# A change to a kernel

A Trainium2 kernel in raw Bass. Each change is traced through the code before it is run; then its result is given, and at the end why.

## The inputs

From the reference program:

~~~python
kernel_name = 'mk_seq_postln_d1_jaxref_r4_feef26'
_drawn_inputs = setup_inputs
def setup_inputs(seed: int=0):
    np.random.seed(seed)
    _w = jnp.asarray
    def _L0_attn_setup():
        import jax, jax.numpy as jnp
        import numpy as np
        B, N, C = (8, 1024, 256)
        key = jax.random.key(seed)
        k1, k2, k3 = jax.random.split(key, 3)
        x = jax.random.normal(k1, (B, N, C), dtype=jnp.float32)
        w_qkv = jax.random.normal(k2, (3 * C, C), dtype=jnp.float32) * C ** (-0.5)
        w_conv1 = jax.random.normal(k3, (C,), dtype=jnp.float32) * C ** (-0.5)
        return {'x': x, 'w_qkv': w_qkv, 'w_conv1': w_conv1}
    _L0_attn_in = _L0_attn_setup()
    def _L0_ffn_setup():
        import jax, jax.numpy as jnp
        import numpy as np
        D = 256
        H = 192
        E = 8
        K = 2
        NS = 2
        ROUTE_SCALE = 1.0
        def _gated_mlp(x, w1, w2):
            h = x @ w1.T
            y, g = jnp.split(h, 2, axis=-1)
            return y * jax.nn.silu(g) @ w2.T
        key = jax.random.key(seed)
        ks = jax.random.split(key, 6)
        s = 0.02
        return {'x': jax.random.normal(ks[0], (2, 256, D), jnp.float32), 'gate_w': jax.random.normal(ks[1], (E, D), jnp.float32) * s, 'W1': jax.random.normal(ks[2], (E, 2 * H, D), jnp.float32) * s, 'W2': jax.random.normal(ks[3], (E, D, H), jnp.float32) * s, 'Ws1': jax.random.normal(ks[4], (2 * NS * H, D), jnp.float32) * s, 'Ws2': jax.random.normal(ks[5], (D, NS * H), jnp.float32) * s}
    _L0_ffn_in = _L0_ffn_setup()
    _d = {'L0_attn_x': _L0_attn_in['x'], 'L0_attn_w_qkv': _L0_attn_in['w_qkv'], 'L0_attn_w_conv1': _L0_attn_in['w_conv1'], 'L0_ffn_gate_w': _L0_ffn_in['gate_w'], 'L0_ffn_W1': _L0_ffn_in['W1'], 'L0_ffn_W2': _L0_ffn_in['W2'], 'L0_ffn_Ws1': _L0_ffn_in['Ws1'], 'L0_ffn_Ws2': _L0_ffn_in['Ws2']}
    _x0 = _d['L0_attn_x']
    _d['L0_attn_x'] = jax.random.normal(jax.random.fold_in(jax.random.key(seed), 1), (2, 2048, 256), dtype=_x0.dtype)
    del _x0
    return _d
def setup_inputs(seed=0):
    import zlib
    import numpy as np
    out = dict(_drawn_inputs(seed))
    spreads = {}
    factors = {'L0_ffn_gate_w': 8.0,
     'L0_ffn_W1': 8.0,
     'L0_ffn_W2': 8.0,
     'L0_ffn_Ws1': 2.875,
     'L0_ffn_Ws2': 2.794}
    for name, (base, spread) in spreads.items():
        noise = np.random.default_rng([zlib.crc32(name.encode()), seed]).standard_normal(out[name].shape)
        drawn = base * np.exp(spread * noise) if base else spread * noise
        out[name] = jnp.asarray(drawn.astype(out[name].dtype))
    for name, factor in factors.items():
        out[name] = (out[name] * factor).astype(out[name].dtype)
    return out
~~~

## The kernel

This version passes the check below. Parts that the changes do not touch are left out, as marked.

~~~python
from contextlib import ExitStack
import numpy as np
import concourse.bass as bass
import concourse.mybir as mybir
F32 = mybir.dt.float32
F32R = mybir.dt.float32r
I32 = mybir.dt.int32
BF16 = mybir.dt.bfloat16
ALU = mybir.AluOpType
ACT = mybir.ActivationFunctionType
AX = mybir.AxisListType
RMAX = bass.bass_isa.ReduceOp.max
RADD = bass.bass_isa.ReduceOp.add
P = 128
B, N, C = 2, 2048, 256
TB = N // P
NT = B * TB
KC = C // P
E, K, H = 8, 2, 192
F = 2 * H
HS = 384
MC = HS // P
G = 4
GT = G * P
NG = NT // G
NP = NG // 2
EPS = 1e-5
SCALE = float(C) ** -0.5
CAP = B * N + P
BLOCKS = (K * B * N + E * (P - 1)) // P
NBK = -(-BLOCKS // 4) * 4
PAIRS = NBK // 2
IDLE = NBK - K * B * N // P
ROWS = E * CAP + IDLE * P
CX = C + 2 + E
DUMMY = K * B * N
# ... lines 37 to 42 stand in the diff
    with ExitStack() as ctx:
        def sb(name, shape, dt=F32):
            return ctx.enter_context(nc.sbuf_tensor(name, shape, dt))
        def sem(name):
            return ctx.enter_context(nc.semaphore(name))
        def pair(name):
            return [sem(f"{name}_even"), sem(f"{name}_odd")]
        xs = sb("xs", [P, NT, C])
        w1hi, w1lo = (sb(f"w1{n}", [P, E, KC, F], F32R) for n in ("hi", "lo"))
# ... lines 52 to 58 left out
        mix = sb("mix", [P, 4, GT])
        stage = sb("stage", [P, 2, 3072])
        ones = sb("ones", [P, P])
        ident = sb("ident", [P, P])
# ... lines 63 to 72 left out
        mv = sb("mv", [P, NT, 2])
# ... lines 74 to 82 left out
        rough = sb("rough", [P, NT])
        half = sb("half", [P, G])
# ... lines 85 to 89 left out
        place = sb("place", [P, NBK], I32)
# ... lines 91 to 95 left out
        begin = sb("begin", [P, E])
# ... lines 97 to 105 left out
        ln2t = sb("ln2t", [P, 5, NT])
        ebase = sb("ebase", [P, E])
        jota = sb("jota", [P, NBK])
# ... lines 109 to 119 stand in the diff
        bank = ctx.enter_context(nc.psum_tensor("bank", [P, 8, 512], F32))
        banks = [bank[:, n] for n in range(8)]
        wq = mix[:, 0, :].rearrange("p (k c) -> p k c", k=KC)
        wv = mix[:, 1, :].rearrange("p (k c) -> p k c", k=KC)
        wkt = mix[:, 2, :].rearrange("p (k c) -> p k c", k=KC)
        sg = [mix[:, n, :] for n in range(2)]
        prod = [mix[:, 2 + n, :] for n in range(2)]
        first = x2[0][:, 0, 0:C]
        wide = [x2[n][:, 1, 0:C] for n in range(B)]
# ... lines 129 to 132 left out
        work = stage[:].rearrange("p h f -> p (h f)")
        xq = [work[:, n * 4 * CX:(n + 1) * 4 * CX].rearrange("p (b c) -> p b c", b=4) for n in range(2)]
        at_sg = 2 * 4 * CX
        at_prod = at_sg + 2 * 2 * H
        at_y = at_prod + 2 * 4 * P
        bsg = [work[:, at_sg + n * 2 * H:at_sg + (n + 1) * 2 * H].rearrange("p (b f) -> p b f", b=2) for n in range(2)]
        bprod = [work[:, at_prod + n * 4 * P:at_prod + (n + 1) * 4 * P].rearrange("p (b f) -> p b f", b=2)
# ... lines 140 to 144 left out
        by = [work[:, at_y + n * 2 * C:at_y + (n + 1) * 2 * C] for n in range(4)]
        xthif, xtlof = (w[:].rearrange("p k t -> p (k t)") for w in (xthi, xtlo))
        hthif, htlof = (w[:].rearrange("p m t -> p (m t)") for w in (hthi, htlo))
        bxhi, bxlo = ([w[:, n * 2 * C:(n + 1) * 2 * C] for n in range(2)] for w in (xthif, xtlof))
        bhhi = [hthif[:, n * 4 * P:(n + 1) * 4 * P].rearrange("p (b k t) -> p b k t", b=2, k=2) for n in range(2)]
        bhlo = [htlof[:, n * 2 * P:(n + 1) * 2 * P].rearrange("p (b t) -> p b t", b=2) for n in range(2)]
        ln2 = [ln2t[:, n] for n in range(5)]
        tokf = tok[:].rearrange("p b t -> p (b t)")
        bank_x, bank_h = banks[0:2], [bank[:, 2 + 2 * n:4 + 2 * n] for n in range(2)]
# ... lines 154 to 157 left out
        s_whi, s_wlo, s_ghi, s_glo = sem("weights_hi"), sem("weights_lo"), sem("gate_hi"), sem("gate_lo")
        s_mem, s_zero, s_set = sem("cleared"), sem("padding_cleared"), sem("constants")
        s_pad = sem("padding_written")
# ... lines 161 to 169 left out
        s_pos, s_slot, s_sc = sem("positions"), sem("slots"), pair("scattered")
# ... lines 171 to 174 left out
        s_hhi, s_ht = sem("hidden_hi"), sem("hidden")
        s_z = [sem(f"shared_psum{u}") for u in range(2)]
        s_zev = [sem(f"shared_added{u}") for u in range(2)]
        s_tb, s_tbl, s_pack = sem("table_steps"), sem("block_table"), sem("experts_packed")
        s_ends = sem("ends_of_regions")
        s_same, s_row, s_to = sem("second_choices"), sem("block_rows"), sem("block_places")
        s_ld = [sem(f"rows_loaded{n}") for n in range(4)]
        s_bxp, s_bxhi, s_bx = sem("rows_t_psum"), sem("rows_t_hi"), sem("rows_t")
        s_bh, s_bsg, s_bpr = sem("expert_hidden"), sem("expert_silu"), sem("expert_product")
        s_bhp, s_bhhi, s_bht = sem("expert_ht_psum"), sem("expert_ht_hi"), sem("expert_ht")
        s_by, s_byev = sem("expert_out"), sem("expert_row")
        s_st = [sem(f"rows_stored{n}") for n in range(4)]
        s_below, s_tanh, s_weight = sem("logits_below"), sem("tanh"), sem("row_weights")
# ... lines 188 to 193 stand in the diff
        block = ctx.enter_context(nc.Block())
        DVE = ["g_row", "g", "max", "rcp", "col", "lmax", "mrow", "neg", "prcp", "s_row", "s"]
# ... lines 196 to 205 left out
        DOTS = ([("agent", 0, t) for t in range(TB)] + [("agent", 1, t) for t in range(EARLY)]
                + [("logit", 0, t) for t in range(TB)] + [("agent", 1, t) for t in range(EARLY, TB)]
                + [("logit", 1, t) for t in range(TB)])
# ... lines 209 to 211 left out
        def hidden(g, m):
            return MC * g + m
# ... lines 214 to 227 stand in the diff
                    + [w[:, 4 * n:4 * n + 4].rearrange("p e c -> p (e c)") for w in (b, r) for n in range(2)])
        HI = parts(ws1hi, ws2hi, w1hi, w2hi, w2rhi)
        LO = parts(ws1lo, ws2lo, w1lo, w2lo, w2rlo)
        PIECES = len(HI)
        DMAS = [1, 1, 2, 2, 2, 2, 1, 1, 2, 2]
        RAW = [ring[n % 3][:, 0:HI[n].shape[1]] for n in range(PIECES)]
        @block.sync
        def _(sp):
            def load_x(q):
                b, t = q * G // TB, q * G % TB
                sp.dma_start(xs[:, q * G:(q + 1) * G, :],
                             x[b].rearrange("(p j) c -> p j c", j=TB)[:, t:t + G, :]).then_inc(s_x[q], 16)
# ... lines 240 to 261 left out
            for n in range(2):
                room_for(6 + n)
                sp.dma_start(RAW[6 + n].rearrange("p (e c) -> p e c", e=4),
                             w2_t[4 * n:4 * n + 4, 0:P].rearrange("e p c -> p e c")).then_inc(s_raw[6 + n], 16)
            for n in range(2):
                room_for(8 + n)
                for h in range(2):
                    sp.dma_start(RAW[8 + n][h * HR:(h + 1) * HR].rearrange("p (e c) -> p e c", e=4),
                                 w2_t[4 * n:4 * n + 4, P:H].rearrange("e p c -> p e c")).then_inc(s_raw[8 + n], 16)
# ... lines 271 to 291 stand in the diff
        @block.gpsimd
        def _(pool):
            pool.memset(ones[:], 1.0).then_inc(s_mem, 1)
            pool.memset(ident[:], 0.0)
            pool.memset(epst[:], EPS)
# ... lines 297 to 299 left out
            pool.memset(half[:], -0.5)
            pool.memset(tri, 1.0)
            pool.memset(clear[:, 0:C], 0.0)
            pool.memset(clear[:, C:CX], float(OUTS)).then_inc(s_mem, 1)
            pool.wait_ge(s_mem, 2)
# ... lines 305 to 353 left out
            for q in range(NG):
                pool.wait_ge(s_slot, q + 1)
                for t in range(G):
                    for k in range(K):
                        pool.indirect_dma_start(
                            rows_in[0:E * CAP, :], bass.IndirectOffsetOnAxis(slot[:, q * G + t, k:k + 1], 0),
# ... lines 360 to 385 stand in the diff
                act.wait_ge(s_raw[n], 16 * DMAS[n])
                act.activation(HI[n], RAW[n], ACT.Copy).then_inc(s_whi, 1)
# ... lines 388 to 400 left out
            def statistics(g):
                tiles = slice(g * G, (g + 1) * G)
                act.wait_ge(s_add, (g + 1) * G)
                act.activation(nmean[:, tiles], rowsum[:, tiles], ACT.Copy, scale=-1.0 / C).then_inc(s_nm, 1)
                act.wait_ge(s_nm, g + 1)
                for t in range(g * G, (g + 1) * G):
                    if t >= 2:
                        act.wait_ge(s_sq, t - 1)
                    act.activation(squares[:, t % 2], xs[:, t, :], ACT.Square, bias=nmean[:, t:t + 1],
                                   accum_out=square[:, t:t + 1]).then_inc(s_sq, 1)
# ... lines 411 to 426 left out
            def normalise(g):
                act.wait_ge(s_rs, 2 * g + 2)
                if g >= 2:
                    act.wait_ge(s_sc[g % 2], 16 * K * G * (g // 2))
                    act.wait_ge(s_zev[1], g - 1)
                for t in range(G):
                    tile = g * G + t
                    ins = act.activation(x2[g % 2][:, t, 0:C], xs[:, tile, :], ACT.Identity,
                                         bias=minus[:, tile:tile + 1], scale=rstd[:, tile:tile + 1])
                ins.then_inc(s_x2, 1)
            def rows_hi(g):
                for k in range(KC):
                    act.wait_ge(s_xtp, KC * g + k + 1)
                    act.activation(xthi[:, k, :], banks[k][:], ACT.Copy).then_inc(s_xhi, 1)
            def silu(g, m):
                act.wait_ge(s_h, hidden(g, m) + 1)
                act.activation(sg[buf(g, m)], banks[5 + 2 * buf(g, m)][:], ACT.Silu).then_inc(s_sg, 1)
# ... lines 444 to 449 stand in the diff
            statistics(1)
            high(9)
            act.preload_act_table(ACT.Silu)
            for g in range(NG):
# ... lines 454 to 456 left out
                if g + 1 < NG:
                    normalise(g + 1)
                hidden_hi(g, 1)
                silu(g, 2)
# ... lines 461 to 466 stand in the diff
                if g == 1:
                    act.wait_ge(s_pe[1], pe_at("value"))
# ... lines 469 to 480 stand in the diff
                if (j := at(-1)) is not None:
                    act.wait_ge(s_bhp, j + 1)
                    act.activation(bhhi[j % 2].rearrange("p b k t -> p (b k t)"), bank_t, ACT.Copy).then_inc(s_bhhi, 1)
                if (j := at(0)) is not None and j % 2 == 0:
                    act.wait_ge(s_below, j // 2 + 1)
                    act.activation(tanh[:], below[:], ACT.Tanh, scale=0.5).then_inc(s_tanh, 1)
                if (j := at(-2)) is not None:
                    act.wait_ge(s_by, j + 1)
                    if j >= 4:
                        act.wait_ge(s_st[j % 4], 32 * (j // 4))
                    act.wait_ge(s_weight, j // 2 + 1)
                    for b in range(2):
                        at_w = 2 * (j % 2) + b
# ... lines 494 to 511 stand in the diff
            pe.wait_ge(s_a, 1)
            for k in range(KC):
                mm = pe.matmul(banks[0][:, 0:C], first[:, k * P:(k + 1) * P], wq[:, k, :],
                               start=(k == 0), stop=(k == KC - 1))
            mm.then_inc(s_apsum, 1)
            def weighted_sum(bank, b, tiles, kind=None):
                for t in tiles:
# ... lines 519 to 521 left out
                    mm = pe.matmul(bank[q, 0:C], padded[:, b, t, :], xs[:, b * TB + t, :], start=(t < 4),
                                   stop=(t >= TB - 4))
                return mm
            def rows_to_columns(at, rows):
                for k in range(KC):
                    mm = pe.matmul(at[:, k * P:(k + 1) * P], rows[:, k * P:(k + 1) * P], ones[:], start=True, stop=True)
                return mm
            def with_matrix(row, spread, matrix):
                for k in range(KC):
                    mm = pe.matmul(row, spread[:, k * P:(k + 1) * P], matrix[:, k, :], start=(k == 0), stop=(k == KC - 1))
# ... lines 532 to 580 left out
            def transposes(g):
                pe.wait_ge(s_x2, g + 1)
                for k in range(KC):
                    for t in range(G):
                        mm = pe.transpose(banks[k][:, t * P:(t + 1) * P], x2[g % 2][:, t, k * P:(k + 1) * P], ident[:])
                    mm.then_inc(s_xtp, 1)
# ... lines 587 to 617 left out
            def second_layer(g, t, chunks):
                bank = banks[4 + 2 * buf(g, 1) + t // 2]
                for m in chunks:
                    steps = [(hthi, ws2hi), (htlo, ws2hi), (hthi, ws2lo)]
                    for a, (ht, w) in enumerate(steps):
                        mm = pe.matmul(bank[:, (t % 2) * C:(t % 2 + 1) * C], ht[:, m, t * P:(t + 1) * P],
# ... lines 624 to 626 left out
            def group(g):
                logits_of(g)
                first_layer(g, 0)
                if g == 1:
                    token_sums(1)
                first_layer(g, 1)
                places(g)
                if g == 1:
                    spread_token_sums(1, banks[3][:, C:2 * C])
                first_layer(g, 2)
                if g == 1:
                    value(1, banks[3][:, 0:C])
                pe.wait_ge(s_ht, hidden(g, 0) + 1)
                pe.wait_ge(s_pr, hidden(g, 1) + 1)
                for t in range(G):
# ... lines 642 to 647 stand in the diff
                if g == 0:
                    token_max(1)
                pe.wait_ge(s_ht, hidden(g, 2) + 1)
# ... lines 651 to 679 stand in the diff
                        e = ids[2 * j + b]
                        for a, (bx, w, k) in enumerate(steps):
                            mm = pe.matmul(bank_h[j % 2][:, b, 0:F], bx[j % 2][:, (2 * b + k) * P:(2 * b + k + 1) * P],
                                           w[:, bass.ds(e, 1), k, :], start=(a == 0), stop=(a == len(steps) - 1))
                    mm.then_inc(s_bh, 1)
                if (j := at(-1)) is not None:
                    pe.wait_ge(s_bpr, j + 1)
                    if j >= 1:
                        pe.wait_ge(s_bht, j)
                    for b in range(2):
                        for k in range(2):
                            mm = pe.transpose(bank_t[:, (2 * b + k) * P:(2 * b + k + 1) * P],
                                              bprod[j % 2][:, b, k * P:(k + 1) * P], ident[:])
                    mm.then_inc(s_bhp, 1)
                if (j := at(-2)) is not None:
                    pe.wait_ge(s_bht, j + 1)
                    if j >= 1:
                        pe.wait_ge(s_byev, j)
                    for b in range(2):
                        e = ids.pop(2 * j + b)
                        first, second = bhhi[j % 2][:, b, 0, :], bhhi[j % 2][:, b, 1, :]
                        steps = [(first, w2hi), (bhlo[j % 2][:, b, :], w2hi), (first, w2lo), (second, w2rhi),
                                 (second, w2rlo)]
                        for a, (ht, w) in enumerate(steps):
                            mm = pe.matmul(bank_y[:, b * C:(b + 1) * C], ht, w[:, bass.ds(e, 1), :],
                                           start=(a == 0), stop=(a == len(steps) - 1))
                    mm.then_inc(s_by, 1)
            pairs(step)
        @block.vector
        def _(vec):
# ... lines 710 to 853 left out
            def slots(g):
                vec.wait_ge(s_pos, g + 1)
                vec.tensor_tensor(slotf[:], banks[2][:, 64:64 + G * E].rearrange("p (t e) -> p t e", t=G),
                                  begin[:].unsqueeze(1).broadcast_to([P, G, E]), ALU.add).then_inc(s_place, 1)
                vec.wait_ge(s_place, g + 1)
                for k in range(K):
                    ins = vec.tensor_tensor(sel[:, k], sel[:, k], slotf[:], ALU.mult)
                ins.then_inc(s_tmp, 1)
                vec.tensor_tensor(begin[:], begin[:], banks[2][:, 64 + G * E:64 + (G + 1) * E], ALU.add)
                vec.wait_ge(s_tmp, g + 1)
                for k in range(K):
                    with nc.allow_low_precision(reason="row numbers below 2**24: exact"):
                        ins = vec.tensor_reduce(slot[:, g * G:(g + 1) * G, k:k + 1], sel[:, k], AX.X, ALU.add)
                ins.then_inc(s_slot, 1)
            steps = [0]
            def table(ins):
# ... lines 870 to 906 stand in the diff
                                  ALU.mult).then_inc(s_pr, 1)
            def hidden_lo(g, m):
                vec.wait_ge(s_hhi, hidden(g, m) + 1)
                vec.tensor_tensor(htlo[:, m, :], prod[buf(g, m)], hthi[:, m, :].bitcast(F32),
                                  ALU.subtract).then_inc(s_ht, 1)
            def add_routed_input(g, u):
                bank = banks[4 + 2 * buf(g, 1) + u]
# ... lines 914 to 919 stand in the diff
                product(g, 0)
                if g + 1 < NG:
                    inverse_std(g + 1)
                if g == 0:
                    token_logits(1, range(4, 10))
                hidden_lo(g, 0)
                product(g, 1)
                if g == 0:
                    token_logits(1, range(10, TB))
                    lane_max(1)
                if g == 1:
                    value_row(1)
# ... lines 932 to 937 stand in the diff
                product(g, 2)
                if after < NG:
                    layer_norm(after, range(2, G))
                hidden_lo(g, 2)
                if g + 1 < NG:
                    rows_lo(g + 1)
# ... lines 944 to 951 stand in the diff
            for g in range(NG):
                group(g)
            def destinations(q):
                quad = slice(4 * q, 4 * q + 4)
                rows = xq[q % 2]
                same = second[:, q % 2].unsqueeze(2)
                vec.tensor_tensor(same, rows[:, :, C + 1:C + 2], bexpf[:, quad].unsqueeze(2),
                                  ALU.is_equal).then_inc(s_same, 1)
                vec.tensor_tensor(below[:], rows[:, :, C + 2:CX], rows[:, :, C + 2:C + 3].broadcast_to([P, 4, E]),
                                  ALU.subtract).then_inc(s_below, 1)
# ... lines 962 to 966 left out
            def weights(q):
                low, exp = exps[:, 0], exps[:, 1]
                vec.wait_ge(s_tanh, q + 1)
                vec.tensor_scalar(low, tanh[:], -1.0, 1.0, ALU.mult, ALU.add).then_inc(s_soft[0], 1)
                vec.wait_ge(s_soft[0], q + 1)
                vec.reciprocal(low, low).then_inc(s_soft[1], 1)
                vec.wait_ge(s_soft[1], q + 1)
                vec.scalar_tensor_tensor(exp, tanh[:], 1.0, low, ALU.add, ALU.mult).then_inc(s_soft[2], 1)
                vec.wait_ge(s_soft[2], q + 1)
                vec.tensor_reduce(share[:, 0], exp, AX.X, ALU.add).then_inc(s_soft[3], 1)
                vec.scalar_tensor_tensor(second[:, q % 2], exp[:, :, 1], -1.0, second[:, q % 2], ALU.add,
                                         ALU.mult).then_inc(s_soft[4], 1)
                vec.wait_ge(s_soft[3], q + 1)
                vec.reciprocal(share[:, 1], share[:, 0]).then_inc(s_soft[5], 1)
# ... lines 981 to 990 stand in the diff
                    vec.wait_ge(s_bsg, j + 1)
                    vec.tensor_tensor(bprod[j % 2][:, :, 0:H], bank_h[j % 2][:, :, 0:H], bsg[j % 2], ALU.mult).then_inc(s_bpr, 1)
                    if j % 2:
                        weights(j // 2)
                if (j := at(-1)) is not None:
                    split = bank_t.rearrange("p (b k t) -> p b k t", b=2, k=2)
                    vec.wait_ge(s_bhhi, j + 1)
# ... lines 998 to 1022 stand in the diff
                vec.wait_ge(s_n[2], q + 1)
                vec.tensor_scalar(work, work, -0.5, 1.5, ALU.mult, ALU.add).then_inc(s_n[3], 1)
                vec.wait_ge(s_n[3], q + 1)
# ... lines 1026 to 1033 stand in the diff
    from concourse.bass_utils import run_bass_kernel_spmd
    def laid(a, *axes):
        return np.ascontiguousarray(np.transpose(inputs[a], axes) if axes else inputs[a])
    nc = bacc.Bacc("TRN2", target_bir_lowering=False, num_devices=1)
    arrays = {
# ... lines 1039 to 1041 left out
        "w_conv": np.ascontiguousarray(np.reshape(inputs["L0_attn_w_conv1"], (KC, P)).T),
# ... lines 1043 to 1053 left out
~~~

## The check

Each version is built for the chip and then run in the instruction-level simulator with its race detector on. The run must end, and the outputs must be finite and agree with the reference within bounds. A version can fail by a data race, a semaphore race, a deadlock, NaN or inf, wrong values, a read of memory that it has not written, or a refusal by the build. The simulator fills memory that was never written with NaN and refuses most reads of bytes that still belong to an earlier tile.

## Change 1, to the kernel above

~~~diff
--- before.py
+++ after.py
@@ -37,6 +37,13 @@
 OUTS = DUMMY + NBK * P
 HR = H - P
 RING = 1536
+FULL = 24
+FULL_AFTER = 4
+CLOSED = 5
+CLOSED_PAIRS = -(-((K * CLOSED * GT + E * (P - 1)) // P) // 2)
+HIDDEN = 2
+COMBINE = CLOSED_PAIRS + 7
+assert FULL * P <= K * FULL_AFTER * GT - E * (P - 1) and FULL % 4 == 0
 def post_norm_layer(nc, x, w_qkv, w_kv_t, w_conv, gate_t, w1_t, w2_t, ws1_t, ws2_t, out):
     rows_in = nc.dram_tensor("rows_in", [ROWS, CX], F32, kind="Internal").ap()
     rows_out = nc.dram_tensor("rows_out", [OUTS, C], F32, kind="Internal").ap()
@@ -109,11 +116,18 @@
         thr = sb("thr", [P, NT])
         te = sb("te", [P, 2, NBK])
         tc = sb("tc", [P, 6, E])
+        taken = sb("taken", [P, E])
+        closed = sb("closed", [P, E])
+        ends = sb("ends", [P, 2, E])
+        lens = sb("lens", [P, 2, E])
+        upto = sb("upto", [P, 2, E])
+        unit = sb("unit", [P, 2 * E])
+        base = sb("base", [P, 2 * E + 1])
+        jump = sb("jump", [P, 2 * E])
         clear = sb("clear", [P, CX])
         eota = sb("eota", [P, E])
         zrow = sb("zrow", [1, E], I32)
         brow = sb("brow", [1, NBK], I32)
-        bexp = sb("bexp", [1, NBK], I32)
         bexpf = sb("bexpf", [P, NBK])
         pack = sb("pack", [1, NBK // 4])
         packed = sb("packed", [1, NBK // 4], I32)
@@ -188,6 +202,7 @@
         s_soft = [sem(f"row_{n}") for n in ("denominators", "reciprocals", "exps", "sums", "shares", "seconds")]
         s_got = [sem(f"results_added{q}") for q in range(NG)]
         s_bst, s_var, s_std = sem("ln2_sums"), sem("ln2_stats"), sem("ln2_std")
+        s_vare, s_rough = sem("ln2_var_eps"), sem("ln2_rough")
         s_n = [sem(f"ln2_newton{n}") for n in range(5)]
         s_shift = sem("ln2_shift")
         s_fin, s_out, s_tick = sem("ln2_ready"), sem("out_stored"), sem("wait_taken")
@@ -214,14 +229,8 @@
         def buf(g, m):
             return hidden(g, m) % 2
         def pairs(step):
-            for j in range(-1, PAIRS + 2):
-                step(lambda d, j=j: j + d if 0 <= j + d < PAIRS else None)
-        def pad_regions(eng, experts):
-            eng.wait_ge(s_mem, 2)
-            eng.wait_ge(s_ends, 1)
-            for e in experts:
-                r = eng.value_load(zrow[0:1, e:e + 1], min_val=0, max_val=ROWS - P)
-                eng.dma_start(rows_in[bass.ds(r, P), :], clear[:]).then_inc(s_pad, 16)
+            for j in range(PAIRS + 2):
+                step(j, lambda d, j=j: j + d if 0 <= j + d < PAIRS else None)
         def parts(s1, s2, a, b, r):
             return ([s1[:].rearrange("p k f -> p (k f)"), s2[:].rearrange("p m c -> p (m c)")]
                     + [a[:, 2 * n:2 * n + 2].rearrange("p e k f -> p (e k f)") for n in range(4)]
@@ -271,21 +280,33 @@
             sp.wait_ge(s_mem, 2)
             for n in range(IDLE):
                 sp.dma_start(rows_in[E * CAP + n * P:E * CAP + (n + 1) * P, :], clear[:]).then_inc(s_pad, 16)
-            pad_regions(sp, range(0, E // 2))
-            for n in range(2):
-                sp.wait_ge(s_sc[n], 16 * K * G * NP)
-            sp.wait_ge(s_pad, 16 * (IDLE + E))
-            sp.wait_ge(s_tbl, 1)
-            sp.wait_ge(s_wlo, PIECES)
-            for j in range(PAIRS):
+            def load_rows(j):
                 if j >= 4:
                     sp.wait_ge(s_bxp, j - 3)
                     sp.wait_ge(s_to, (j - 4) // 2 + 1)
                 for b in (2 * j, 2 * j + 1):
                     r = sp.value_load(brow[0:1, b:b + 1], min_val=0, max_val=ROWS - P)
                     sp.dma_start(xq[j // 2 % 2][:, b % 4], rows_in[bass.ds(r, P), :]).then_inc(s_ld[j % 4], 16)
+            sp.wait_ge(s_wlo, PIECES)
+            for n in range(2):
+                sp.wait_ge(s_sc[n], 16 * K * G * (FULL_AFTER // 2))
+            sp.wait_ge(s_tbl, 1)
+            for j in range(4):
+                load_rows(j)
+            sp.wait_ge(s_ends, 1)
+            for e in range(E):
+                r = sp.value_load(zrow[0:1, e:e + 1], min_val=0, max_val=ROWS - P)
+                sp.dma_start(rows_in[bass.ds(r, P), :], clear[:]).then_inc(s_pad, 16)
+            for j in range(4, FULL // 2):
+                load_rows(j)
+            for n in range(2):
+                sp.wait_ge(s_sc[n], 16 * K * G * NP)
+            sp.wait_ge(s_pad, 16 * (IDLE + E))
+            sp.wait_ge(s_tbl, 2)
+            for j in range(FULL // 2, PAIRS):
+                load_rows(j)
             for q in range(NG):
-                sp.wait_ge(s_fin, q + 1)
+                sp.wait_ge(s_fin, 2 * q + 2)
                 sp.dma_start(out[q * G // TB].rearrange("(p j) c -> p j c", j=TB)[:, q * G % TB:q * G % TB + G, :],
                              xs[:, q * G:(q + 1) * G, :]).then_inc(s_out, 16)
             sp.wait_ge(s_out, 16 * NG)
@@ -360,26 +381,46 @@
                             x2[q % 2][:, t, :], None).then_inc(s_sc[q % 2], 16)
                 if q + 2 < NG:
                     rough_rstd(q + 2)
-            pool.wait_ge(s_tbl, 1)
-            for q in range(NBK // 4):
-                pool.wait_ge(s_to, q + 1)
-                for j in (2 * q, 2 * q + 1):
-                    pool.wait_ge(s_byev, j + 1)
-                    for b in range(2):
-                        pool.indirect_dma_start(
-                            rows_out[:, :], bass.IndirectOffsetOnAxis(place[:, 2 * j + b:2 * j + b + 1], 0),
-                            by[j % 4][:, b * C:(b + 1) * C], None).then_inc(s_st[j % 4], 16)
+            results = rows_out[0:DUMMY].rearrange("(k b p j) c -> k b p j c", k=K, b=B, p=P)
+            def add_results(q, k):
+                if k:
+                    pool.wait_ge(s_got[q], 16)
+                pool.dma_start(xs[:, q * G:(q + 1) * G, :], results[k, q * G // TB][:, q * G % TB:q * G % TB + G],
+                               accum_op=ALU.add).then_inc(s_got[q], 16)
+            def rough_rstd2(q):
+                tiles = slice(q * G, (q + 1) * G)
+                pool.wait_ge(s_var, 2 * q + 2)
+                pool.tensor_scalar(ln2[0][:, tiles], mv[:, tiles, 1], EPS, None, ALU.add).then_inc(s_vare, 1)
+                pool.wait_ge(s_vare, q + 1)
+                pool.tensor_tensor(ln2[1][:, tiles], ln2[0][:, tiles], half[:], ALU.pow).then_inc(s_rough, 1)
+            ADDS = [(0, 0), (1, 0), (0, 1)]
+            for q in range(2, CLOSED):
+                ADDS += [(q, 0), (q - 1, 1)]
+            ADDS += [(CLOSED - 1, 1)]
+            for j in range(PAIRS):
+                if j % 2 == 0:
+                    pool.wait_ge(s_to, j // 2 + 1)
+                if (q := j - COMBINE) % 2 == 0 and 0 <= q // 2 < HIDDEN:
+                    rough_rstd2(q // 2)
+                pool.wait_ge(s_byev, j + 1)
+                for b in range(2):
+                    pool.indirect_dma_start(
+                        rows_out[:, :], bass.IndirectOffsetOnAxis(place[:, 2 * j + b:2 * j + b + 1], 0),
+                        by[j % 4][:, b * C:(b + 1) * C], None).then_inc(s_st[j % 4], 16)
+                if j == CLOSED_PAIRS:
+                    for n in range(4):
+                        pool.wait_ge(s_st[n], 32 * (CLOSED_PAIRS // 4))
+                    for u in range(2):
+                        pool.wait_ge(s_zev[u], CLOSED)
+                if 0 <= j - CLOSED_PAIRS < len(ADDS):
+                    add_results(*ADDS[j - CLOSED_PAIRS])
             for n in range(4):
                 pool.wait_ge(s_st[n], 32 * (PAIRS // 4))
             for u in range(2):
                 pool.wait_ge(s_zev[u], NG)
-            results = rows_out[0:DUMMY].rearrange("(k b p j) c -> k b p j c", k=K, b=B, p=P)
             for k in range(K):
-                for q in range(NG):
-                    if k:
-                        pool.wait_ge(s_got[q], 16)
-                    pool.dma_start(xs[:, q * G:(q + 1) * G, :], results[k, q * G // TB][:, q * G % TB:q * G % TB + G],
-                                   accum_op=ALU.add).then_inc(s_got[q], 16)
+                for q in range(CLOSED, NG):
+                    add_results(q, k)
         @block.scalar
         def _(act):
             def high(n):
@@ -444,6 +485,9 @@
             def hidden_hi(g, m):
                 act.wait_ge(s_pr, hidden(g, m) + 1)
                 act.activation(hthi[:, m, :], prod[buf(g, m)], ACT.Copy).then_inc(s_hhi, 1)
+            def block_hi(j):
+                act.wait_ge(s_bxp, j + 1)
+                act.activation(bxhi[j % 2], bank_x[j % 2], ACT.Copy).then_inc(s_bxhi, 1)
             normalise(0)
             rows_hi(0)
             high(8)
@@ -461,6 +505,8 @@
                 hidden_hi(g, 2)
                 if g + 1 < NG:
                     rows_hi(g + 1)
+                else:
+                    block_hi(0)
                 if g == 0:
                     value_exp(1)
                     act.preload_act_table(ACT.Silu)
@@ -469,12 +515,17 @@
                     act.activation(att[:], banks[3][:, 0:C], ACT.Copy).then_inc(s_row1, 1)
                 if g + LN_AHEAD < NG:
                     statistics(g + LN_AHEAD)
-            pad_regions(act, range(E // 2, E))
-            act.preload_act_table(ACT.Silu)
-            def step(at):
+            def finish_tiles(q, tiles):
+                act.wait_ge(s_shift, q + 1)
+                for t in tiles:
+                    ins = act.activation(xs[:, t, :], xs[:, t, :], ACT.Identity, bias=ln2[4][:, t:t + 1],
+                                         scale=ln2[3][:, t:t + 1])
+                ins.then_inc(s_fin, 1)
+            def halves(q, h):
+                return range(q * G + 2 * h, q * G + 2 * h + 2)
+            def step(i, at):
                 if (j := at(1)) is not None:
-                    act.wait_ge(s_bxp, j + 1)
-                    act.activation(bxhi[j % 2], bank_x[j % 2], ACT.Copy).then_inc(s_bxhi, 1)
+                    block_hi(j)
                 if (j := at(0)) is not None:
                     act.wait_ge(s_bh, j + 1)
                     act.activation(bsg[j % 2], bank_h[j % 2][:, :, H:F], ACT.Silu).then_inc(s_bsg, 1)
@@ -494,18 +545,19 @@
                         ins = act.activation(by[j % 4][:, b * C:(b + 1) * C], bank_y[:, b * C:(b + 1) * C], ACT.Copy,
                                              scale=weight[:, j // 2 % 2, at_w:at_w + 1])
                     ins.then_inc(s_byev, 1)
+                if 0 <= (n := i - COMBINE - 4) < 2 * HIDDEN:
+                    finish_tiles(n // 2, halves(n // 2, n % 2))
             pairs(step)
+            for n in range(PAIRS + 2 - COMBINE - 4, 2 * HIDDEN):
+                finish_tiles(n // 2, halves(n // 2, n % 2))
             act.preload_act_table(ACT.Sqrt)
             std = ln2[0]
-            for q in range(NG):
+            for q in range(HIDDEN, NG):
                 tiles = slice(q * G, (q + 1) * G)
-                act.wait_ge(s_var, q + 1)
+                act.wait_ge(s_var, 2 * q + 2)
                 act.activation(std[:, tiles], mv[:, tiles, 1], ACT.Sqrt, bias=epst[:]).then_inc(s_std, 1)
-                act.wait_ge(s_shift, q + 1)
-                for t in range(q * G, (q + 1) * G):
-                    ins = act.activation(xs[:, t, :], xs[:, t, :], ACT.Identity, bias=ln2[4][:, t:t + 1],
-                                         scale=ln2[3][:, t:t + 1])
-                ins.then_inc(s_fin, 1)
+                for h in range(2):
+                    finish_tiles(q, halves(q, h))
         @block.tensor
         def _(pe):
             pe.wait_ge(s_wq, 32)
@@ -642,6 +694,10 @@
                     second_layer(g, t, [0])
                 if g + 1 < NG:
                     transposes(g + 1)
+                else:
+                    block_transposes(0)
+                    pe.wait_ge(s_pack, 1)
+                    load_experts(0)
                 pe.wait_ge(s_ht, hidden(g, 1) + 1)
                 for t in range(G):
                     second_layer(g, t, [1])
@@ -651,29 +707,34 @@
                 for u in range(2):
                     second_layer(g, 2 * u, [2])
                     second_layer(g, 2 * u + 1, [2]).then_inc(s_z[u], 1)
-            transposes(0)
-            for g in range(NG):
-                group(g)
-            pe.wait_ge(s_tbl, 1)
-            pe.wait_ge(s_zev[1], NG)
-            pe.wait_ge(s_wlo, PIECES)
-            pe.wait_ge(s_pack, 1)
             ids = {}
             def load_experts(q):
                 word = pe.value_load(packed[0:1, q:q + 1], min_val=0, max_val=E ** 4 - 1)
                 for k in range(4):
                     ids[4 * q + k] = pe.snap((word >> (3 * k)) & (E - 1))
-            def step(at):
+            def block_transposes(j):
+                pe.wait_ge(s_ld[j % 4], 32 * (j // 4 + 1))
+                for b in range(2):
+                    for k in range(KC):
+                        mm = pe.transpose(bank_x[j % 2][:, (2 * b + k) * P:(2 * b + k + 1) * P],
+                                          xq[j // 2 % 2][:, (2 * j + b) % 4, k * P:(k + 1) * P], ident[:])
+                mm.then_inc(s_bxp, 1)
+            transposes(0)
+            for g in range(NG):
+                group(g)
+            pe.wait_ge(s_wlo, PIECES)
+            pe.wait_ge(s_slot, NG)
+            def step(i, at):
                 if (j := at(1)) is not None:
-                    pe.wait_ge(s_ld[j % 4], 32 * (j // 4 + 1))
-                    for b in range(2):
-                        for k in range(KC):
-                            mm = pe.transpose(bank_x[j % 2][:, (2 * b + k) * P:(2 * b + k + 1) * P],
-                                              xq[j // 2 % 2][:, (2 * j + b) % 4, k * P:(k + 1) * P], ident[:])
-                    mm.then_inc(s_bxp, 1)
+                    block_transposes(j)
                 if (j := at(0)) is not None:
-                    if j % 2 == 0:
+                    if j % 2 == 0 and j:
+                        if 2 * j == FULL:
+                            pe.wait_ge(s_pack, 2)
                         load_experts(j // 2)
+                    if j == 1:
+                        for u in range(2):
+                            pe.wait_ge(s_zev[u], NG)
                     pe.wait_ge(s_bx, j + 1)
                     steps = [(bx, w, k) for bx, w in ((bxhi, w1hi), (bxlo, w1hi), (bxhi, w1lo)) for k in range(KC)]
                     for b in range(2):
@@ -870,37 +931,76 @@
                 steps[0] += 1
                 ins.then_inc(s_tb, 1)
                 vec.wait_ge(s_tb, steps[0])
-            count, nblk, last, unit = (tc[:, n, :] for n in range(4))
+            count, blocks, last, first_of = (tc[:, n, :] for n in range(4))
+            flat_ends, flat_lens, flat_upto = (a[:].rearrange("p h e -> p (h e)") for a in (ends, lens, upto))
             bid, start = te[:, 0, :], te[:, 1, :]
-            space = stage[:, 1, :]
-            grid = [space[:, n * NBK * E:(n + 1) * NBK * E].rearrange("p (j e) -> p j e", e=E) for n in range(2)]
-            over = space[:, 2 * NBK * E:2 * NBK * E + E * NT].rearrange("p (e t) -> p e t", e=E)
-            def block_table():
-                vec.wait_ge(s_slot, NG)
+            early = work[:, at_y:at_y + 4 * 2 * C]
+            late = mix[:].rearrange("p n t -> p (n t)")
+            REST = NBK - FULL
+            def grid_of(space, blocks, parts):
+                return space[:, 0:blocks * parts].rearrange("p (j s) -> p j s", s=parts)
+            def blocks_of(dst, space, compare, lowest):
+                over = space[:, 0:E * (NT - lowest)].rearrange("p (e t) -> p e t", e=E)
+                table(vec.tensor_tensor(count, begin[:], ebase[:], ALU.subtract))
+                table(vec.tensor_tensor(over, thr[:, lowest:NT].unsqueeze(1).broadcast_to([P, E, NT - lowest]),
+                                        count.unsqueeze(2).broadcast_to([P, E, NT - lowest]), compare))
+                table(vec.tensor_reduce(dst, over, AX.X, ALU.add))
+            def pack_experts(quads):
+                near = [bexpf[0:1, :].rearrange("o (q f) -> o q f", f=4)[:, quads, f] for f in range(4)]
+                table(vec.tensor_copy(pack[:, quads], near[3]))
+                for k in (2, 1):
+                    table(vec.scalar_tensor_tensor(pack[:, quads], pack[:, quads], float(E), near[k], ALU.mult, ALU.add))
+                vec.scalar_tensor_tensor(packed[:, quads], pack[:, quads], float(E), near[0], ALU.mult,
+                                         ALU.add).then_inc(s_pack, 1)
+            def full_blocks():
+                vec.wait_ge(s_slot, FULL_AFTER)
                 vec.wait_ge(s_wlo, PIECES)
-                vec.tensor_copy(zrow[:], begin[0:1, :]).then_inc(s_ends, 1)
-                vec.memset(unit, 1.0)
-                table(vec.tensor_tensor(count, begin[:], ebase[:], ALU.subtract))
-                table(vec.tensor_tensor(over, thr[:].unsqueeze(1).broadcast_to([P, E, NT]),
-                                        count.unsqueeze(2).broadcast_to([P, E, NT]), ALU.is_lt))
-                table(vec.tensor_reduce(nblk, over, AX.X, ALU.add))
-                table(vec.tensor_tensor_scan(last, unit, nblk, 0.0, ALU.mult, ALU.add))
-                table(vec.tensor_tensor(grid[0], jota[:].unsqueeze(2).broadcast_to([P, NBK, E]),
-                                        last.unsqueeze(1).broadcast_to([P, NBK, E]), ALU.is_ge))
-                table(vec.tensor_tensor(grid[1], grid[0], nblk.unsqueeze(1).broadcast_to([P, NBK, E]), ALU.mult))
-                vec.tensor_reduce(bid, grid[0], AX.X, ALU.add)
-                table(vec.tensor_reduce(start, grid[1], AX.X, ALU.add))
-                vec.tensor_scalar(bexpf[:], bid, float(E - 1), None, ALU.min)
-                vec.tensor_scalar(bexp[:], bid[0:1], float(E - 1), None, ALU.min)
-                table(vec.tensor_tensor(start, jota[:], start, ALU.subtract))
-                table(vec.tensor_scalar(bid, bid, float(CAP), None, ALU.mult))
-                table(vec.scalar_tensor_tensor(brow[:], start[0:1], float(P), bid[0:1], ALU.mult, ALU.add))
-                vec.engine_nop().then_inc(s_tbl, 1)
-                near = [bexpf[0:1, :].rearrange("o (q f) -> o q f", f=4)[:, :, f] for f in range(4)]
-                table(vec.tensor_copy(pack[:], near[3]))
-                for k in (2, 1):
-                    table(vec.scalar_tensor_tensor(pack[:], pack[:], float(E), near[k], ALU.mult, ALU.add))
-                vec.scalar_tensor_tensor(packed[:], pack[:], float(E), near[0], ALU.mult, ALU.add).then_inc(s_pack, 1)
+                vec.memset(unit[:], 1.0)
+                blocks_of(blocks, early, ALU.is_le, 1)
+                table(vec.tensor_tensor_scan(last, unit[:, 0:E], blocks, 0.0, ALU.mult, ALU.add))
+                table(vec.tensor_tensor(first_of, last, blocks, ALU.subtract))
+            def full_rows():
+                grid = grid_of(early, FULL, E - 1)
+                at, rows = slice(0, FULL), base[:, 0:E]
+                table(vec.scalar_tensor_tensor(rows, first_of, float(-P), ebase[:], ALU.mult, ALU.add))
+                table(vec.tensor_tensor(jump[:, 0:E - 1], base[:, 1:E], base[:, 0:E - 1], ALU.subtract))
+                table(vec.tensor_tensor(grid, jota[:, at].unsqueeze(2).broadcast_to([P, FULL, E - 1]),
+                                        last[:, 0:E - 1].unsqueeze(1).broadcast_to([P, FULL, E - 1]), ALU.is_ge))
+                table(vec.tensor_reduce(bexpf[:, at], grid, AX.X, ALU.add))
+                table(vec.tensor_tensor(grid, grid, jump[:, 0:E - 1].unsqueeze(1).broadcast_to([P, FULL, E - 1]), ALU.mult))
+                table(vec.tensor_reduce(start[:, at], grid, AX.X, ALU.add))
+                vec.scalar_tensor_tensor(brow[:, at], jota[0:1, at], float(P), start[0:1, at], ALU.mult,
+                                         ALU.add).then_inc(s_tbl, 1)
+                table(vec.tensor_scalar(last, last, float(FULL), None, ALU.min))
+                table(vec.scalar_tensor_tensor(taken[:], first_of, float(FULL), last, ALU.min, ALU.subtract))
+            def rest_counts():
+                blocks_of(ends[:, 1], late, ALU.is_lt, 0)
+                vec.tensor_copy(ends[:, 0], closed[:])
+                vec.tensor_tensor(lens[:, 0], closed[:], taken[:], ALU.add)
+                table(vec.tensor_tensor(lens[:, 1], ends[:, 1], closed[:], ALU.subtract))
+                table(vec.tensor_tensor_scan(flat_upto, unit[:], flat_lens, float(FULL), ALU.mult, ALU.add))
+                vec.tensor_scalar(base[:, 2 * E:2 * E + 1], flat_upto[:, 2 * E - 1:2 * E], float(-P), float(E * CAP),
+                                  ALU.mult, ALU.add)
+                table(vec.tensor_tensor(flat_ends, flat_ends, flat_upto, ALU.subtract))
+                table(vec.scalar_tensor_tensor(base[:, 0:2 * E].rearrange("p (h e) -> p h e", h=2), ends[:], float(P),
+                                               ebase[:].unsqueeze(1).broadcast_to([P, 2, E]), ALU.mult, ALU.add))
+                table(vec.tensor_tensor(jump[:], base[:, 1:2 * E + 1], base[:, 0:2 * E], ALU.subtract))
+            def rest_grid():
+                table(vec.tensor_tensor(grid_of(late, REST, 2 * E),
+                                        jota[:, FULL:NBK].unsqueeze(2).broadcast_to([P, REST, 2 * E]),
+                                        flat_upto.unsqueeze(1).broadcast_to([P, REST, 2 * E]), ALU.is_ge))
+                table(vec.tensor_reduce(bid[:, FULL:NBK], grid_of(late, REST, 2 * E), AX.X, ALU.add))
+            def rest_jumps():
+                grid = grid_of(late, REST, 2 * E)
+                table(vec.tensor_tensor(grid, grid, jump[:].unsqueeze(1).broadcast_to([P, REST, 2 * E]), ALU.mult))
+                table(vec.tensor_reduce(start[:, FULL:NBK], grid, AX.X, ALU.add))
+            def rest_rows():
+                at = slice(FULL, NBK)
+                table(vec.scalar_tensor_tensor(start[0:1, at], jota[0:1, at], float(P), start[0:1, at], ALU.mult, ALU.add))
+                vec.tensor_scalar(brow[:, at], start[0:1, at], base[0:1, 0:1], None, ALU.add).then_inc(s_tbl, 1)
+                table(vec.tensor_scalar(start[:, at], bid[:, at], float(E), float(-E), ALU.is_ge, ALU.mult))
+                table(vec.scalar_tensor_tensor(bexpf[:, at], bid[:, at], float(2 * E - 1), start[:, at], ALU.min, ALU.add))
+                pack_experts(slice(FULL // 4, NBK // 4))
             def product(g, m):
                 vec.wait_ge(s_sg, hidden(g, m) + 1)
                 vec.tensor_tensor(prod[buf(g, m)], banks[4 + 2 * buf(g, m)][:], sg[buf(g, m)],
@@ -914,6 +1014,9 @@
                 vec.wait_ge(s_z[u], g + 1)
                 vec.tensor_tensor(xs[:, g * G + 2 * u:g * G + 2 * u + 2, :], bank[:].rearrange("p (t c) -> p t c", t=2),
                                   x2[g % 2][:, 2 * u:2 * u + 2, 0:C], ALU.add).then_inc(s_zev[u], 1)
+            def block_lo(j):
+                vec.wait_ge(s_bxhi, j + 1)
+                vec.tensor_tensor(bxlo[j % 2], bank_x[j % 2], bxhi[j % 2].bitcast(F32), ALU.subtract).then_inc(s_bx, 1)
             def group(g):
                 after = g + LN_AHEAD
                 route(g)
@@ -932,6 +1035,9 @@
                 if after < NG:
                     layer_norm(after, range(0, 2))
                 slots(g)
+                if g + 1 == NG:
+                    vec.wait_ge(s_slot, NG)
+                    vec.tensor_copy(zrow[:], begin[0:1, :]).then_inc(s_ends, 1)
                 hidden_lo(g, 1)
                 if g == 1:
                     value_spread(1, banks[3][:, C:2 * C])
@@ -944,8 +1050,19 @@
                 if g == 0:
                     token_max(1)
                     token_shift(1)
+                if g + 1 == FULL_AFTER:
+                    full_blocks()
+                if g == FULL_AFTER:
+                    full_rows()
+                if g + 1 == CLOSED:
+                    blocks_of(closed[:], early, ALU.is_lt, 0)
+                if g == CLOSED:
+                    pack_experts(slice(0, FULL // 4))
+                    for n in range(2):
+                        vec.memset(bprod[n][:, :, H:2 * P], 0.0)
                 if g + 1 == NG:
-                    block_table()
+                    block_lo(0)
+                    rest_counts()
                 for u in range(2):
                     add_routed_input(g, u)
             rows_lo(0)
@@ -981,10 +1098,9 @@
                 vec.wait_ge(s_soft[5], q + 1)
                 vec.scalar_tensor_tensor(weight[:, q % 2], second[:, q % 2], 1.0, share[:, 1], ALU.add,
                                          ALU.mult).then_inc(s_weight, 1)
-            def step(at):
+            def step(i, at):
                 if (j := at(1)) is not None:
-                    vec.wait_ge(s_bxhi, j + 1)
-                    vec.tensor_tensor(bxlo[j % 2], bank_x[j % 2], bxhi[j % 2].bitcast(F32), ALU.subtract).then_inc(s_bx, 1)
+                    block_lo(j)
                     if j % 2:
                         destinations(j // 2)
                 if (j := at(0)) is not None:
@@ -998,25 +1114,35 @@
                     vec.tensor_tensor(bhlo[j % 2], split[:, :, 0], bhhi[j % 2][:, :, 0].bitcast(F32), ALU.subtract)
                     vec.tensor_tensor(bhhi[j % 2][HR:P, :, 1], split[0:HR, :, 1], bhhi[j % 2][0:HR, :, 1].bitcast(F32),
                                       ALU.subtract).then_inc(s_bht, 1)
-            for n in range(2):
-                vec.memset(bprod[n][:, :, H:2 * P], 0.0)
-            pairs(step)
-            def statistics(q):
+                if i == 0:
+                    rest_grid()
+                if i == 1:
+                    rest_jumps()
+                if i == 2:
+                    rest_rows()
+                if 0 <= (n := i - COMBINE) < 2 * HIDDEN:
+                    statistics(n // 2, n % 2)
+                if (n := i - COMBINE - 3) % 2 == 0 and 0 <= n // 2 < HIDDEN:
+                    scale_and_shift(n // 2)
+            def statistics(q, h):
                 vec.wait_ge(s_got[q], 16 * K)
-                for t in range(G):
+                for t in (2 * h, 2 * h + 1):
                     ins = vec.bn_stats(bst[:, t, :], xs[:, q * G + t, :])
                 ins.then_inc(s_bst, 1)
-                vec.wait_ge(s_bst, q + 1)
-                for t in range(G):
+                vec.wait_ge(s_bst, 2 * q + h + 1)
+                for t in (2 * h, 2 * h + 1):
                     ins = vec.bn_aggr(mv[:, q * G + t, :], bst[:, t, :])
                 ins.then_inc(s_var, 1)
             def scale_and_shift(q):
                 tiles = slice(q * G, (q + 1) * G)
                 mean, var = mv[:, tiles, 0], mv[:, tiles, 1]
                 std, rough, work, fine, shift = (a[:, tiles] for a in ln2)
-                vec.wait_ge(s_std, q + 1)
-                vec.reciprocal(rough, std).then_inc(s_n[0], 1)
-                vec.wait_ge(s_n[0], q + 1)
+                if q < HIDDEN:
+                    vec.wait_ge(s_rough, q + 1)
+                else:
+                    vec.wait_ge(s_std, q + 1 - HIDDEN)
+                    vec.reciprocal(rough, std).then_inc(s_n[0], 1)
+                    vec.wait_ge(s_n[0], q + 1 - HIDDEN)
                 vec.tensor_tensor(work, rough, rough, ALU.mult).then_inc(s_n[1], 1)
                 vec.wait_ge(s_n[1], q + 1)
                 vec.scalar_tensor_tensor(work, var, EPS, work, ALU.add, ALU.mult).then_inc(s_n[2], 1)
@@ -1026,8 +1152,10 @@
                 vec.tensor_tensor(fine, rough, work, ALU.mult).then_inc(s_n[4], 1)
                 vec.wait_ge(s_n[4], q + 1)
                 vec.scalar_tensor_tensor(shift, mean, -1.0, fine, ALU.mult, ALU.mult).then_inc(s_shift, 1)
-            for q in range(NG):
-                statistics(q)
+            pairs(step)
+            for q in range(HIDDEN, NG):
+                for h in range(2):
+                    statistics(q, h)
                 scale_and_shift(q)
 def kernel(**inputs):
     import concourse.bacc as bacc
~~~

### Trace

**Step 1. Hunks in order.**
- - Constants: FULL 24, FULL_AFTER 4, CLOSED 5, CLOSED_PAIRS, HIDDEN 2, COMBINE.
- Eight small SBUF tensors are added and `bexp` is removed. Semaphores `s_vare` and `s_rough` are added.
- `pairs` runs i = 0..PAIRS+1; `pad_regions` is gone.
- SP: blocks load in three phases around the pads; `s_fin` counts by two.
- Pool: result adds are interleaved with scatters, plus `rough_rstd2`.
- ACT: `block_hi(0)` moves into group 7; `finish_tiles` goes by halves.
- PE: `block_transposes(0)` and `load_experts(0)` run in group 7; waits change on `s_pack`, `s_zev`, `s_slot`.
- DVE: the table is split over groups 3, 4, 5, 7 and steps 0..2, with scratch `early` (stage) and `late` (mix). Statistics go by halves.

**Step 2. Constants.** BLOCKS = 9208//128 = 71, NBK = 72, PAIRS = 36, IDLE = 8. The assertion compares 3072 with 4096-1016 = 3080 and holds. CLOSED_PAIRS: 6136//128 = 47, so 24. COMBINE = 31. REST = 48.

**Step 3. Can SP read a full block before its rows land?** SP waits `s_sc[n]` >= 16·8·2 = 256. Group 4 also increments `s_sc[0]`, so could it fill the count? `normalise(4)` waits `s_sc[0]` >= 256 before x2 of group 4 exists, and the same holds for group 5 and `s_sc[1]`. The count therefore means groups 0..3. Later scatters write slots at or beyond `begin`, outside floor(count/128) blocks. Pads write `[begin, begin+128)`, also outside. In the old code pads and group 7's scatter were likewise unordered on `rows_in`, with disjoint rows. No overlap of bytes.

**Step 4. Full block table.** `blocks_of(blocks, early, ALU.is_le, 1)` counts thr = 128..3968 at or below the count, if `thr` holds t·P (its writer is left out): a floor. `first_of` is the exclusive prefix. The row is j·128 + Σjump + base[0], with base[0] = 0, which gives ebase_e + (j-first_e)·128. At least 24 full blocks exist, and `bexpf` <= 7, a sum over E - 1 columns. Each dependent operation waits through `table`. `full_blocks` waits `s_slot` 4. For `closed` in group 4, is the update of `begin` waited for? `full_rows` runs first in that group, and its `table` waits follow the update in DVE order.

**Step 5. Rest table.** taken = min(first,24) - min(last,24), a negative count. lens[0] = closed - used, lens[1] = all - closed. The scan starts at 24. base = (ends - upto)·128 + ebase, and base[16] = E·CAP - 128·total. For block j in segment s the row is ebase + (ends - (upto-j))·128, as intended. Zero-length segments are passed through both jumps. Idle block j lands at E·CAP + (j-total)·128; total >= 64 leaves at most eight. Expert: min(bid,15) minus 8 when bid >= 8, so bid 16 gives 7. `brow` reads `start` before the next instruction rewrites it, on the same engine in FIFO order: a read before a write. The pointer scalar `base[0:1, 0:1]` is fp32 `[1,1]`, which the Trainium skill's VectorE page allows. The new shapes agree: 48×16 = 768 floats of `late`, 24×7 and 8×32 of `early`.

**Step 6. Scratch overlap.** `early` is work[3920:5968], the by buffers. ACT first writes them at step 2, long after group 4. `late` in group 7 covers sg[0] (256 floats); its last reader `product(7,1)` is an earlier DVE instruction. At step 0 it reaches sg[1], read by `product(7,2)`. The prod buffers begin at 1024, beyond 768. `early` and the xq loads (0:2128) need the weight ring free; DVE and SP both wait `s_wlo` PIECES. Nothing printed in the Pool scatter loop or the DVE group increments `s_wlo`, so the wait in group 3 shows no cycle. Lines 129 to 132, which may place `squares` or `tri`, are left out and cannot be judged.

**Step 7. Group 7 on PE.** `block_transposes(0)` writes bank 0. Its last readers, the hi and lo copies of group 7, feed `first_layer(7,·)`, earlier in PE order; the waits inside it are left out. It waits `s_ld[0]` 32: SP needs `s_tbl` 1 (group 4). `load_experts(0)` needs `s_pack` 1 (group 5). No cycle. `block_hi(0)` overwrites xthi[:,0] after `s_bxp` 1, which follows all of `first_layer(7,·)`; `block_lo(0)` follows it.

**Step 8. PSUM in the pair loop.** Step 0 writes banks 2 and 3. `pe.wait_ge(s_slot, NG)` covers the bank 2 reads in `slots(7)`. Bank 3's printed uses date from group 1. Step 1 writes banks 4 and 5 after both `s_zev` reach 8; `second_layer(7)` used exactly these (buf 0). Banks 6 and 7 were read by silu and product (7,2), and PE waited `s_ht` for 24. Middle trip i = 12: `2*j == FULL` waits `s_pack` 2, set at DVE step 2. SP's load 12 waits `s_tbl` 2, set at the same step, whose inputs are pairs 0..3, loaded earlier.

**Step 9. Loading back-pressure.** load_rows(4) needs `s_bxp` 1 and `s_to` 1. `destinations(0)` runs at step 0, because at(1) = 1 is odd. Pair 0's load never waits on the loop. Pads precede load 4 and need only `s_ends`, issued after `s_slot` 8. All 16 pads give `s_pad` 256.

**Step 10. Are results complete before they are added?** Pool waits `s_st[n]` >= 192 after issuing pair 24, which also increments `s_st[0]`. Could pair 24 stand in for pair 20? ACT wrote by[0] for pair 24 only after `s_st[0]` >= 32·6, and Pool waited `s_byev` 25. So pair 20 had landed. The other three semaphores have no later DMA in flight. Rows of groups 0..4 lie in blocks 0..46, inside pairs 0..23. Later scatters hit other tokens' rows or the dummy rows. The ten adds run at j = 24..33; each second add waits `s_got` 16, which the DMA page's warning about two accumulates requires. xs is ready by `s_zev` 5.

**Step 11. Tail cycles.** Pool at j = 31 waits `s_var` 2 from DVE step 32. That step needs ACT through its at(-1) part of step 32; ACT step 31 needs pair 25 stored, already issued. Load 33 needs `s_bxp` 30. Pool's next wait, at j = 33, is `s_var` 4 (DVE step 34), which needs pairs up to 27 stored: issued. Before it, pair 32 needs ACT step 34, which asks for pair 28. DVE step 34 waits `s_rough` 1; ACT step 35 waits `s_shift` 1; DVE step 36 waits `s_rough` 2; ACT step 37 waits `s_shift` 2. Each is produced by something earlier.

**Step 12. Counts.** `s_bst` 2q+h+1, `s_var` 2q+2 and `s_fin` 2q+2 match two increments per q. `s_std` and `s_n[0]` start at q = 2 with q+1-HIDDEN. ACT's leftover range(3,4) finishes q = 1, half 1. The Pool operands are all SBUF; `rough` is ln2[1], as DVE reads it. The bprod padding is zeroed in group 5 and later writes stop at H.

**Step 13. Space.** The tensors' own sizes grow by 452 - 288 bytes per partition, and two semaphores are added; the totals cannot be formed.

**Step 14. Weighing.** No printed line leads to a fault. The riskiest new access is the read of `rows_out` beside later scatters, closed by `pool.wait_ge(s_st[n], 32 * (CLOSED_PAIRS // 4))` together with the 47-block bound. What remains is the unseen placement of views in `stage`, and tight space. The forecast is a pass.

Verdict before the run: it passes the check (chance of passing: 77 in 100).

### Result

The version failed with a data race.

~~~text
RaceCondition: Single-core race (core 0)
WRITE(te) without proper synchronization with prior op READ(te) which is DVE instruction #535, but this WRITE is only synchronized with DVE instructions through #534.
Prior Instruction I-8394 : DVE TensorScalarPtr wait:S[table_steps]>=32 out=[dt.int32@brow_set+24:[[72, 1], [1, 48]]] in=[dt.float32@te_set+96:[[144, 1], [1, 48]], dt.float32@base_set:[[17, 1], [1, 1]]] op0=AluOpType.add reverse0=False op1=AluOpType.bypass reverse1=False apply_transpose=False is_tensor_scalar_addr=False is_scalar_tensor_tensor=False is_tensor_tensor_scan=False negate_second_output=False  update:S[block_table]++1
Current Instruction I-8395 : DVE TensorScalarPtr out=[dt.float32@te_set+96:[[144, 128], [1, 48]]] in=[dt.float32@te_set+24:[[144, 128], [1, 48]], 8, -8] op0=AluOpType.is_ge reverse0=False op1=AluOpType.mult reverse1=False apply_transpose=False is_tensor_scalar_addr=False is_scalar_tensor_tensor=False is_tensor_tensor_scan=False negate_second_output=False  update:S[table_steps]++1
~~~

## Trying a fix

The READ, I-8394 (DVE #535), is the `brow[:, at]` operation in `rest_rows`: it takes `start[0:1, at]`, at `te_set+96` because 72 + FULL is 96. I-8395 is the next `table` operation, which overwrites `start[:, at]`. Counting calls gives 5, 8, 3, 3, 8, 2, 2 and 1 from `full_blocks` to the first one in `rest_rows`: 32. That wait covers #534 only. #535 increments `s_tbl` instead, and DVE waits for nothing after it. The change added this reuse of `start`; step 5 noted the pair but relied on FIFO order. A repair can make DVE wait for the read's completion. `vec.wait_ge(s_tbl, 2)` does so without delaying SP's signal or needing scratch space. The brow operation in `full_rows` is followed by writes of `last` and `taken`, not `start`, so it needs none.

~~~diff
--- before.py
+++ after.py
@@ -999,4 +999,5 @@
                 table(vec.scalar_tensor_tensor(start[0:1, at], jota[0:1, at], float(P), start[0:1, at], ALU.mult, ALU.add))
                 vec.tensor_scalar(brow[:, at], start[0:1, at], base[0:1, 0:1], None, ALU.add).then_inc(s_tbl, 1)
+                vec.wait_ge(s_tbl, 2)
                 table(vec.tensor_scalar(start[:, at], bid[:, at], float(E), float(-E), ALU.is_ge, ALU.mult))
                 table(vec.scalar_tensor_tensor(bexpf[:, at], bid[:, at], float(2 * E - 1), start[:, at], ALU.min, ALU.add))
~~~

`s_tbl` is raised once in `full_rows` and once here, so 2 means that #535 has finished, and only then is `start` rewritten. The wait needs only earlier DVE work, so it adds no cycle, count or space. The half-wise statistics keep their `bst` reuse ordered by `s_bst`. A later race stays possible, most likely between the result adds and the indirect scatters on `rows_out`, or from a left-out line; a pass is more likely. Chance of passing: 82 in 100.

The patched version passed the check.

The pass confirms the repair: DVE waits until the `brow` read has completed before it overwrites `start`, which cures the race in the simulator's check, though the patched version was not run on a chip. It keeps the rest of the change. A flag held in `late`, whose last reader has been waited for after `rest_jumps`, could serve instead; that was not tested.

## Why change 1 failed

The deciding rule comes from the message: even on one engine, here DVE, a write over bytes that an earlier operation reads needs a wait or an explicit drain that covers that read. Before the change, `block_table` passed its `brow` operation through `table` and rewrote neither operand afterwards.

On a chip the outcome is unclear (not run). The skill's PSUM page calls VectorE's queue strict FIFO, and its VectorE page reports stale reads for read-after-write; neither statement decides a write after a read.

The trace in hindsight. Step 5 found the exact pair: "`brow` reads `start` before the next instruction rewrites it, on the same engine in FIFO order: a read before a write." It closed the suspicion on issue order, assuming that an earlier DVE read has finished when the next DVE write begins. The VectorE page describes a DRAIN after each operation, but it also says that a next operation that is not held starts earlier, so it does not guarantee that order.

The printed code showed the gap: the `brow` line stands outside `table(...)`, and no `vec.wait_ge` stood between it and the write. The patched version puts one there.

Step 6 used the same weak reason for `sg[0]`, "an earlier DVE instruction". The printed closure there is `hidden_lo(7, 1)`: its wait on `s_hhi` follows ACT's wait on `s_pr`, which `product(7, 1)` increments. Step 14's sentence "No printed line leads to a fault" was false: it ranked the `rows_out` read as riskiest while an open pair stood in step 5.

To carry over. When DVE scratch is reused in a rewritten chain, find for each overwrite the DVE wait or explicit drain that covers the completion of the last read of those bytes. A read that increments only a semaphore meant for another engine gives the next DVE write no such cover under this checker by itself. DVE must first drain explicitly, or wait on that semaphore, on the completion of a later DVE operation, or on another engine's signal that follows the read's completion.
